# A change to a kernel

A Trainium2 kernel in raw Bass. Each change is traced through the code before it is run; then its result is given, and at the end why.

## The inputs

From the reference program:

~~~python
kernel_name = 'mk_vit_tower_d1_tok_img256_r4_248e32'
~~~

The reference program's inputs, by name, type and shape:

~~~text
x: float32 [32, 64, 64, 64]
L0_tok_ln_q_w: float32 [64]
L0_tok_ln_q_b: float32 [64]
L0_tok_Wq: float32 [64, 64]
L0_tok_ln_kv_w: float32 [64]
L0_tok_ln_kv_b: float32 [64]
L0_tok_Wkv: float32 [128, 64]
L0_tok_proj_w: float32 [64, 64]
L0_tok_proj_b: float32 [64]
L0_attn_Wx: float32 [64, 128]
L0_attn_bx: float32 [128]
L0_attn_Wbc: float32 [64, 256]
L0_attn_bbc: float32 [256]
L0_attn_Wd: float32 [64, 128]
L0_attn_bd: float32 [128]
L0_attn_Wy: float32 [128, 64]
L0_attn_by: float32 [64]
L0_ffn_w1s: float32 [255, 64]
L0_ffn_b1s: float32 [255]
L0_ffn_w2s: float32 [255, 64, 64]
L0_ffn_b2s: float32 [255, 64]
~~~

## The kernel

This version passes the check below. Parts that the changes do not touch are left out, as marked.

~~~python
import numpy as np
import concourse.bass as bass
from concourse import mybir
from contextlib import ExitStack
F32 = mybir.dt.float32
F32R = mybir.dt.float32r
ALU = mybir.AluOpType
ACT = mybir.ActivationFunctionType
AX = mybir.AxisListType
P = 128
B, C, HW = 32, 64, 64
S = 4
TH = HW // S
TOK = TH * TH
NP = S * S
HEADS = 8
HD = C // HEADS
PIX = HW * HW
TILES = B // 2
# ... lines 20 to 27 left out
def front(nc, ctx, banks, x):
    f = {}
    for slot, parts in ((1, (("w_p", (4, N_ST), F32), ("w_d", (2, N_ST), F32), ("w_y", (C,), F32), ("b_p", (5,), F32), ("top_d", (1,), F32), ("top", (1,), F32),
                             ("eps", (1,), F32), ("part_above", (2,), F32), ("xn2", (2, TOK), F32), ("mag", (2 * TOK,), F32), ("decay", (2, 2 * TOK), F32),
                             ("om", (2, 2 * TOK), F32))),
                        (2, (("w1", (256,), F32), ("b1", (256,), F32), ("b1_rest", (256,), F32), ("b1_part", (2, 256), BF16),
                             ("b1_sum", (256,), BF16), ("sq2", (TOK,), F32), ("r2", (TOK,), F32), ("drive", (2 * TOK,), F32), ("states", (2 * TOK,), F32),
# ... lines 35 to 49 left out
    f["proj"] = banks.enter_context(nc.psum_tensor("s_proj", [P, 2, CH], F32))
# ... lines 51 to 57 left out
def half(b):
    return slice(C * b, C * b + C)
def tokenizer(nc, ctx, A, h1, avg, cen, x, f):
    def sb(name, shape, dt=F32):
        return ctx.enter_context(nc.sbuf_tensor(name, shape, dt))
    def bank(name):
        return ctx.enter_context(nc.psum_tensor(name, [P, CH], F32))
    def sem(name):
        return ctx.enter_context(nc.semaphore(name))
# ... lines 67 to 87 left out
    w_in = sb("w_in", [P, 4 * C + 8])
    w_ld, vec = w_in[:, 0:4 * C].rearrange("p (k d) -> p k d", k=4), w_in[:, 4 * C:4 * C + 8]
    w_sc = sb("w_sc", [P, 3, C])
    w_kv = sb("w_kv", [P, 2, C])
    gq = sb("gq", [P, C])
# ... lines 93 to 119 left out
    LO, HI = slice(0, C), slice(C, P)
# ... lines 121 to 125 left out
    def _(sp):
        sp.dma_start(w_in[:, 0:4 * C + 5], A["tok_in"]).then_inc(loaded, 16)
# ... lines 128 to 133 left out
    def _(pool):
# ... lines 135 to 145 left out
        step(g.memset(avg[:, :], 1.0 / C))
        for m in range(2):
            v = avg[:, C * m:C * m + C]
            band(v, 0.0, -C * m, [[0, C]], 1, C * m + C - 1, [[0, C]], -1)
# ... lines 150 to 159 left out
        for e in range(2):
            for b in range(2):
                v = msel[:, e, 16 * e + 8 * b:16 * e + 8 * b + 8]
                step(g.memset(v, 1.0 / C))
                band(v, 0.0, -C * b, [[0, 8]], 1, C * b + C - 1, [[0, 8]], -1)
        step(g.memset(e_sw[:, :, :], 1.0))
        for b in range(2):
            band(e_sw[:, :, C * b:C * b + C], 0.0, C * (1 - b), [[16 * HD, NCH], [1, C]], -HD, HD - 1 - C * (1 - b), [[-16 * HD, NCH], [-1, C]], HD)
    @block.vector
    def _(v):
        nc.vector.memset(eps[:, :], EPS).then_inc(folded, 1)
        def pool_part(i):
            n = LOAD_ORDER[i]
            nc.vector.tensor_reduce(rs2[:, 64 * n:64 * n + 64].rearrange("p (h w) -> p h w", w=TH),
                                    x[:, 0, PART * n:PART * n + PART].rearrange("p (h s w u) -> p h w s u", s=S, w=TH, u=S),
                                    AX.XY, ALU.add).then_inc(done["pooled"] if i == 3 else folded, 1)
        v.wait_ge(masks, CENTRED)
        nc.vector.tensor_scalar(avg_px[:, :], avg[:, :], 1.0 / NP, None, ALU.mult).then_inc(folded, 1)
# ... lines 178 to 184 left out
        nc.vector.tensor_tensor(vec[:, 7:8], b_s[:, 2:3], vec[:, 4:5], ALU.add).then_inc(folded, 1)
    @block.tensor
    def _(pe):
# ... lines 188 to 191 left out
        for h in (LO, HI):
            nc.tensor.matmul(b_k[0][h, 0:3 * C], cen[h, h], w_sc[h, :, :].rearrange("p k d -> p (k d)"), start=True, stop=True)
# ... lines 194 to 197 left out
    def live(t):
        return 0 <= t < TILES
# ... lines 200 to 209 left out
    b_p2, b_d, b_l2 = f["proj"], f["bank_delta"], f["bank_ln2"]
    two = lambda a: a.rearrange("p (b t) -> p b t", b=2)
    @block.sync
    def _(sp):
# ... lines 214 to 222 left out
        for b in range(2):
            sp.dma_start(f["w_p"][half(b), :, :], w).then_inc(loaded, 16)
        sp.dma_start(f["b_p"][:, 0:4], A["scan_biases"]).then_inc(loaded, 16)
        for b in range(2):
            sp.dma_start(f["b_p"][half(b), 4:5], A["L0_attn_by"].rearrange("(c o) -> c o", o=1)).then_inc(loaded, 16)
        sp.dma_start(f["w_y"][:, :], A["L0_attn_Wy"]).then_inc(loaded, 16)
        sp.wait_ge(f["is_zeroed"], ZEROED)
        slot_free(sp, TILES - 2)
        for b in range(2):
            sp.dma_start(f["w_d"][half(b), b, :], w[:, 3, :]).then_inc(loaded, 16)
        for b in range(2):
            sp.dma_start(f["b1"][C * b:C * b + 3, 0:NODES], A["b1r"].broadcast_to([3, NODES])).then_inc(loaded, 16)
            sp.dma_start(f["w1"][half(b), 0:NODES], A["w1T"]).then_inc(loaded, 16)
    @block.scalar
    def _(act):
# ... lines 238 to 256 left out
        def pool_bias(t):
# ... lines 258 to 262 left out
            a.activation(h1[:, TOK * t:TOK * t + TOK], rs2[:, 0:TOK], ACT.Identity, scale=1.0 / NP, bias=vec[:, 7:8]).then_inc(done["pooled_biased"], 1)
# ... lines 264 to 270 left out
        def q_ln(t):
# ... lines 272 to 274 left out
            a.activation(rq[:, :], rq[:, :], ACT.Ln, bias=eps[:, :]).then_inc(done["q_ln"], 1)
# ... lines 276 to 280 left out
        def q_final(t):
# ... lines 282 to 288 left out
            a.activation(q4[:, t % 2, :, :].rearrange("p h (w s) -> p (h w) s", s=S),
                         qs[:, :].rearrange("p (n s) -> p n s", s=1).broadcast_to([P, TOK, S]),
                         ACT.Identity, bias=vec[:, 5:6]).then_inc(done["q_ready"], 1)
# ... lines 292 to 303 left out
        def kv_ln(t):
# ... lines 305 to 307 left out
            a.activation(rkv[:, :], rkv[:, :], ACT.Ln, bias=eps[:, :]).then_inc(done["kv_ln"], 1)
# ... lines 309 to 330 left out
        a.activation(w_sc[:, 0, :], w_ld[:, 0, :], ACT.Identity, scale=vec[:, 0:1]).then_inc(copied, 1)
        a.activation(w_sc[:, 1:3, :], w_ld[:, 1:3, :], ACT.Identity, scale=vec[:, 2:3]).then_inc(copied, 1)
        act.wait_ge(prod, 1)
        a.activation(w_kv[:, :, :], b_k[0][:, C:3 * C].rearrange("p (k d) -> p k d", k=2), ACT.Copy).then_inc(copied, 1)
        a.activation(gq[:, :], b_k[0][:, 0:C], ACT.Identity, scale=C ** -0.5 / NP).then_inc(copied, 1)
        a.activation(vec[:, 6:7], b_s[:, 1:2], ACT.Copy).then_inc(copied, 1)
        a.activation(vec[:, 5:6], b_s[:, 0:1], ACT.Identity, scale=C ** -0.5).then_inc(copied, 1)
# ... lines 338 to 361 left out
        mag, sq2, r2, b_p, eps2 = (f[n] for n in "mag sq2 r2 b_p eps".split())
# ... lines 363 to 366 left out
        a.activation(r2[:, :], b_l2[:, TOK:2 * TOK], ACT.Ln, bias=eps2[:, :]).then_inc(f["is_ln2"], 1)
# ... lines 368 to 371 left out
        a.activation(mag[:, :], b_d[:, :], ACT.Relu, scale=-1.0, bias=f["top_d"][:, :]).then_inc(f["is_below_top"], 1)
        act.wait_ge(f["is_below_top"], 1)
        a.activation(mag[:, :], mag[:, :], ACT.Exp, scale=-1.0, bias=f["top"][:, :]).then_inc(f["is_exp_delta"], 1)
        act.wait_ge(f["is_exp_delta"], 1)
        a.activation(mag[:, :], mag[:, :], ACT.Ln, bias=1.0).then_inc(f["is_softplus"], 1)
# ... lines 377 to 381 left out
        a.activation(f["om"][:, 0, :], f["decay"][:, 0, :], ACT.Identity, scale=-1.0, bias=1.0).then_inc(f["is_one_minus"], 1)
        act.wait_ge(f["is_var2"], 2)
        act.wait_ge(f["is_norm2"], 1)
        a.activation(r2[:, :], b_l2[:, TOK:2 * TOK], ACT.Ln, bias=eps2[:, :]).then_inc(f["is_ln2"], 1)
# ... lines 386 to 390 left out
    def _(pool):
        g = nc.gpsimd
        H2 = TH // 2
        def halve(t, h):
# ... lines 395 to 401 left out
            g.tensor_tensor(half_px[:, s, :, :], v[:, s, 0:2, :], v[:, s, 2:4, :], ALU.add).then_inc(done["px_halved"], 1)
        def quarter(t, h):
# ... lines 404 to 409 left out
            g.tensor_tensor(quarter_px[:, s, :], half_px[:, s, 0, :], half_px[:, s, 1, :], ALU.add).then_inc(done["px_quartered"], 1)
        def fold_rows(t, e):
# ... lines 412 to 418 left out
            g.tensor_tensor(p1, v[:, :, 0:2, :], v[:, :, 2:4, :], ALU.add).then_inc(done["halved"], 1)
        def fold_row(t, e):
# ... lines 421 to 427 left out
            g.tensor_tensor(dst, p1[:, :, :, 0, :], p1[:, :, :, 1, :], ALU.add).then_inc(done["quartered"], 1)
        def fold_pairs(t):
# ... lines 430 to 435 left out
            g.tensor_tensor(pre3[:, :, :], p2[:, :, 0:2], p2[:, :, 2:4], ALU.add).then_inc(done["paired"], 1)
        def fold_last(t):
# ... lines 438 to 442 left out
            g.tensor_tensor(pre4[:, :], pre3[:, :, 0], pre3[:, :, 1], ALU.add).then_inc(done["folded"], 1)
        def part_masks():
# ... lines 445 to 448 left out
            for b in range(2):
                for k in range(2):
                    pool.wait_ge(mask, n)
                    g.affine_select(out=above[:, k:2], in_=above[:, k:2], compare_op=ALU.not_equal, fill=0.0, base=-C * b - k, pattern=[[0, 2 - k]], channel_multiplier=1).then_inc(mask, 1)
# ... lines 453 to 467 left out
    def _(v):
# ... lines 469 to 471 left out
        def pool_last(t):
# ... lines 473 to 478 left out
            d.tensor_reduce(rs2[:, 0:TOK], quarter_px[:, :, :].rearrange("p h (w u) -> p (h w) u", u=S), AX.X, ALU.add).then_inc(done["pooled"], 1)
        def qk_mul(t, n):
# ... lines 481 to 488 left out
            d.tensor_tensor(qk[:, slot(n), :].rearrange("p (h s w) -> p h s w", s=S, w=HW),
                            b_k[n % 2][:, :].rearrange("p (h s w) -> p h s w", s=S, w=HW),
                            q4[:, t % 2, 2 * j:2 * j + 2, :].rearrange("p h (o w) -> p h o w", o=1).broadcast_to([P, 2, S, HW]),
                            ALU.mult).then_inc(done["qk_ready"], 1)
        def va_mul(t, i):
# ... lines 494 to 502 left out
            d.tensor_tensor(va[:, at:at + 3:2, :], spread_bank(t, i)[:, :, :], v_sb[:, t % 2, n:n + 2, :], ALU.mult).then_inc(done["va_ready"], 1)
# ... lines 504 to 512 left out
        hb = lambda a, h: a[:, TH * h:TH * h + TH].rearrange("p (a w u) -> p a w u", a=1, u=1).broadcast_to([P, S, TH, S])
        def scale_scores(t):
# ... lines 515 to 518 left out
            d.tensor_tensor(b_s[:, :], b_s[:, :], rkv[:, :], ALU.mult).then_inc(done["scores_scaled"], 1)
# ... lines 520 to 531 left out
        def sum_exps(t):
# ... lines 533 to 535 left out
            d.tensor_reduce(sm[:, :].rearrange("p (h w) -> p h w", w=TH),
                            b_s[:, :].rearrange("p (h s w u) -> p h w s u", h=2, s=S, u=S), AX.XY, ALU.add).then_inc(done["exp_sum"], 1)
        def scale_exps(t):
# ... lines 539 to 541 left out
            d.tensor_tensor(b_s[:, :], b_s[:, :], rkv[:, :], ALU.mult).then_inc(done["exps_scaled"], 1)
# ... lines 543 to 547 left out
        def weigh(t):
# ... lines 549 to 554 left out
            for h in range(2):
                d.tensor_tensor(hs(a_sb, h), hs(b_s, h), hb(rc, h), ALU.mult).then_inc(done["weights"], 1)
        def q_var(t):
# ... lines 558 to 560 left out
            d.scalar_tensor_tensor(rq[:, :], rq[:, :], -1.0, b_x[:, TOK:2 * TOK], ALU.mult, ALU.add).then_inc(done["q_var"], 1)
        def q_scale(t):
# ... lines 563 to 568 left out
            d.tensor_tensor(qs[:, :], b_x[:, 0:TOK], rq[:, :], ALU.mult).then_inc(done["q_scaled"], 1)
        def finish(t):
# ... lines 571 to 574 left out
            dst = h1[:, TOK * t:TOK * t + TOK]
            d.tensor_tensor(dst, b_x[:, 0:TOK], dst, ALU.add).then_inc(done["h1_ready"], 1)
        def zero_front():
# ... lines 578 to 583 left out
            d.memset(f["w1"][:, NODES:256], 0.0).then_inc(zeroed, 1)
        def delta_limit():
            v.wait_ge(f["is_loaded"], FRONT_LOADS)
            d.tensor_scalar(f["top_d"][:, :], f["b_p"][:, 3:4], -1.0, DELTA_TOP, ALU.mult, ALU.add).then_inc(f["is_negated"], 1)
        def bias_parts():
            b1, rest, part, above, total, parts = (f[n] for n in "b1 b1_rest b1_part part_above b1_sum is_parts".split())
# ... lines 590 to 592 left out
            d.scalar_tensor_tensor(rest[:, :], part[:, 0, :], above[:, 0:1], b1[:, :], ALU.mult, ALU.add).then_inc(parts, 1)
# ... lines 594 to 596 left out
            d.scalar_tensor_tensor(rest[:, :], part[:, 1, :], above[:, 1:2], rest[:, :], ALU.mult, ALU.add).then_inc(parts, 1)
            v.wait_ge(parts, 4)
            d.tensor_copy(total[:, :], rest[:, :]).then_inc(parts, 1)
        def normalise_first(i):
            v.wait_ge(f["is_rstd2"], i + 1)
            d.tensor_tensor(f["xn2"][:, i, :], b_l2[:, 0:TOK], f["r2"][:, :], ALU.mult).then_inc(f["is_norm2"], 1)
        def scan_first():
            om, decay, drive, states, y, b_p = (f[n] for n in "om decay drive states y b_p".split())
            v.wait_ge(f["is_proj_bx"], 1)
            v.wait_ge(f["is_one_minus"], 1)
            d.scalar_tensor_tensor(two(om[:, 0, :]), b_p2[:, :, 0:TOK], b_p[:, 1:2], two(om[:, 0, :]), ALU.add, ALU.mult).then_inc(f["is_gated"], 1)
            v.wait_ge(f["is_gated"], 1)
            d.scalar_tensor_tensor(two(drive[:, :]), b_p2[:, :, TOK:2 * TOK], b_p[:, 0:1], two(om[:, 0, :]), ALU.add, ALU.mult).then_inc(f["is_driven"], 1)
            v.wait_ge(f["is_driven"], 1)
            v.wait_ge(f["is_decayed"], 1)
            for b in range(2):
                s = slice(TOK * b, TOK * b + TOK)
                d.tensor_tensor_scan(states[:, s], decay[:, 0, s], drive[:, s], 0.0, ALU.mult, ALU.add).then_inc(f["is_scanned"], 1)
            v.wait_ge(f["is_scanned"], 2)
            v.wait_ge(f["is_proj_c"], 1)
            d.scalar_tensor_tensor(two(y[:, :]), b_p2[:, :, 0:TOK], b_p[:, 2:3], two(states[:, :]), ALU.add, ALU.mult).then_inc(f["is_gated_y"], 1)
# ... lines 618 to 657 left out
    def _(pe):
        mm = nc.tensor.matmul
# ... lines 660 to 771 left out
        def centre_first(i):
# ... lines 773 to 777 left out
            mm(b_l2[:, 0:TOK], cen[:, :], h1[:, TOK * i:TOK * i + TOK], start=True, stop=True).then_inc(f["is_centred2"], 1)
# ... lines 779 to 790 left out
        def inputs_first():
            pe.wait_ge(done["va_ready"], 4 * TILES)
            pe.wait_ge(f["is_norm2"], 1)
            for at, kind in ((0, 1), (TOK, 0)):
                for b in range(2):
                    j = mm(b_p2[:, b, at:at + TOK], f["w_p"][half(b), kind, :], f["xn2"][half(b), 0, :], start=True, stop=True)
            j.then_inc(f["is_proj_bx"], 1)
        def outputs_first():
            pe.wait_ge(f["is_driven"], 1)
            for b in range(2):
                j = mm(b_p2[:, b, 0:TOK], f["w_p"][half(b), 2, :], f["xn2"][half(b), 0, :], start=True, stop=True)
# ... lines 802 to 857 left out
LEVELS = 8
# ... lines 859 to 861 left out
GRP = 32
# ... lines 863 to 870 left out
CHN, QC = TILES // 2, 8
EARLY_CHUNKS = CHN - 2
EARLY = 16
LATE = NBLK - EARLY
def scan_and_route(nc, ctx, banks, A, h1, avg, cen, f, wt, gid, row0, ident, rows_d):
    def sb(name, shape, dt=F32):
        return ctx.enter_context(nc.sbuf_tensor("r_" + name, shape, dt))
    def sem(name):
        return ctx.enter_context(nc.semaphore("r_" + name))
    w_p, w_d, w_y, b_p, top_d, top, w1, b1_sum, eps = (f[n] for n in "w_p w_d w_y b_p top_d top w1 b1_sum eps".split())
    sq2, r2, xn2, mag, drive, states, y, decay, om, lg = (f[n] for n in "sq2 r2 xn2 mag drive states y decay om lg".split())
    sq3, r3 = (sb(n, [P, TOK]) for n in ("sq3", "r3"))
    xn3, h2 = (sb(n, [P, 2, TOK]) for n in ("xn3", "h2"))
    pay = sb("pay", [P, 2, QC, ROW])
    bits = sb("bits", [P, 2, LEVELS - 1, QC])
    pw = sb("pw", [P, 2, QC, 2])
    right, left = (sb(n, [P, QC]) for n in ("right", "left"))
    grp = sb("grp", [P, QC])
    group_no, region = sb("group_no", [P, GRP]), sb("region", [P, GRP])
    hot = sb("hot", [P, QC + 1, GRP], BF16)
    tri, one = sb("tri", [P, P], BF16), sb("one", [P, P], BF16)
    base = sb("base", [P, 2, GRP])
    rank, slot, slot_i = sb("rank", [P, QC, GRP]), sb("slot", [P, QC]), sb("slot_i", [P, 2, QC], I32)
# ... lines 894 to 901 left out
    def bank(name, n=1):
        return banks.enter_context(nc.psum_tensor("s_" + name, [P, n, CH], F32))
    b_p2, b_d, b_l2, b_g = f["proj"], f["bank_delta"], f["bank_ln2"], bank("logits", 2)
    b_l3, b_t = (bank(n)[:, 0, :] for n in ("ln3", "turn"))
    consts, filled, table, wt_ready = (sem(n) for n in "consts filled table wt_ready".split())
# ... lines 907 to 910 left out
    centred3, squared3, var3, ln3, rstd3, norm3 = (sem(n + "3") for n in "centred squared var ln rstd norm".split())
    y_out, h2_ready = sem("y_out"), sem("h2_ready")
    h_rows, h_kept, x_rows, x_kept, logits, logits_kept = (sem(n) for n in "h_rows h_kept x_rows x_kept logits logits_kept".split())
    chosen, magnitudes, grouped, hot_ready, ranked, ranks_used, rank_hot, slotted, slots_ready, weights, steps, tables_ready = (sem(n) for n in
        "chosen magnitudes grouped hot_ready ranked ranks_used rank_hot slotted slots_ready weights steps tables_ready".split())
# ... lines 916 to 920 left out
    CONST_LN, CONST_ROUTE, CONST_ALL, CONST_TABLE = 2, 9, 13, 21
    COUNT, ENDS, LEAD = (slice(448 + i, 449 + i) for i in range(3))
    def live(c):
        return 0 <= c < CHN
    table_loads, late = [0], {}
    @block.sync
    def _(sp):
# ... lines 928 to 932 left out
        sp.wait_ge(consts, CONST_ALL)
# ... lines 934 to 938 left out
        sp.dma_start(heads[:, 0:(BLK - 1) * ROW], pads.broadcast_to([GRP, (BLK - 1) * ROW])).then_inc(filled, 16)
        w2 = A["w2T"]
        for l in range(6):
            k, side = l // 2, l % 2
            n0, cn = 2 ** l - 1, 2 ** l
            if l == 5:
                ld(wt[half(side), :, k + 1, :], w2[:, n0:n0 + cn, :])
                continue
            r = GRP // cn
            for v in range(cn):
                ld(wt[half(side), v * r:(v + 1) * r, k + 1, :], w2[:, n0 + v:n0 + v + 1, :].broadcast_to([C, r, C]))
        for side in range(2):
            ld(wt[half(side), :, 4, :], w2[:, 63:127, :].rearrange("d (g u) o -> d g u o", u=2)[:, :, side, :])
            for m in range(2):
                ld(wt[half(side), :, 5 + m, :], w2[:, 127:255, :].rearrange("d (g u) o -> d g u o", u=4)[:, :, 2 * m + side, :])
        b2 = A["L0_ffn_b2s"]
        for first, slot in ((PATH0, BIAS_EVEN), (PATH0 + UNITS, BIAS_ODD)):
            for l in range(6):
# ... lines 957 to 959 left out
                ld(wt[q:q + 1, :, slot, :].rearrange("q (v r) o -> q v r o", r=r),
                   b2[n0:n0 + cn, :].rearrange("(q v r) o -> q v r o", q=1, r=1).broadcast_to([1, cn, r, C]))
# ... lines 962 to 969 left out
    def _(pool):
        g = nc.gpsimd
        n = [0]
        def step(ins):
            ins.then_inc(consts, 1)
            n[0] += 1
            pool.wait_ge(consts, n[0])
        step(g.memset(ident[:, :], 0.0))
        step(g.affine_select(out=ident[:, :], in_=ident[:, :], compare_op=ALU.not_equal, fill=1.0, base=0, pattern=[[-1, P]], channel_multiplier=1))
        step(g.memset(hot[:, QC, :], 0.0))
# ... lines 980 to 984 left out
        step(g.memset(one[:, :], 1.0))
# ... lines 986 to 1004 left out
        def path_weights(c):
# ... lines 1006 to 1009 left out
            if c > 1:
                pool.wait_ge(scattered[c % 2], 16 * QC * (c // 2))
            u = lambda k: pay[:, q, :, P0 + 6 + k]
            done(g.iota(pay[:, q, :, ID0:ID0 + 1].bitcast(I32), pattern=[[P, QC], [0, 1]], base=P * QC * c, channel_multiplier=1))
            done(g.tensor_tensor(u(1), pw[:, q, :, 0], bits[:, q, 5, :], ALU.mult))
            done(g.tensor_tensor(right[:, :], pw[:, q, :, 1], bits[:, q, 5, :], ALU.mult))
# ... lines 1016 to 1018 left out
            done(g.tensor_tensor(u(5), right[:, :], bits[:, q, 6, :], ALU.mult))
            pool.wait_ge(weights, m[0])
            done(g.tensor_tensor(u(4), right[:, :], u(5), ALU.subtract))
            done(g.tensor_tensor(u(3), left[:, :], bits[:, q, 6, :], ALU.mult))
# ... lines 1023 to 1025 left out
        def scatter(c, k):
# ... lines 1027 to 1032 left out
            if c < EARLY_CHUNKS - 1:
                if k == 1:
                    pool.wait_ge(decayed, 2 * (c + 2) + 2)
                if k == 2:
                    pool.wait_ge(x_kept, 2 * (c + 1) + 1)
                if k == 3 and live(c + 3):
                    pool.wait_ge(exp_delta, 2 * (c + 3) + 1)
                if k == 4:
                    pool.wait_ge(h2_ready, 2 * (c + 2) + 2)
                if k == 5:
                    pool.wait_ge(logits_kept, 4 * (c + 2) + 1)
# ... lines 1044 to 1053 stand in the diff
    @block.scalar
    def _(act):
        a = nc.scalar
        def square2(c, k):
            if not live(c):
                return
            i = 2 * c + k
            act.wait_ge(centred2, i + 1)
            if i > 0:
                act.wait_ge(var2, i)
            a.activation(sq2[:, :], b_l2[:, 0:TOK], ACT.Square).then_inc(squared2, 1)
        def log_var2(c, k):
# ... lines 1066 to 1071 left out
            a.activation(r2[:, :], b_l2[:, TOK:2 * TOK], ACT.Ln, bias=eps[:, :]).then_inc(ln2, 1)
# ... lines 1073 to 1077 left out
        def delta_kept(c, k):
# ... lines 1079 to 1084 left out
            a.activation(mag[:, :], b_d[:, :], ACT.Relu, scale=-1.0, bias=top_d[:, :]).then_inc(below_top, 1)
        def delta_exp(c, k):
# ... lines 1087 to 1089 left out
            a.activation(mag[:, :], mag[:, :], ACT.Exp, scale=-1.0, bias=top[:, :]).then_inc(exp_delta, 1)
        def soft_plus(c, k):
# ... lines 1092 to 1094 left out
            a.activation(mag[:, :], mag[:, :], ACT.Ln, bias=1.0).then_inc(softplus, 1)
        def decay_exp(c, k):
            if not live(c):
                return
            i = 2 * c + k
            act.wait_ge(softplus, i + 1)
            if i > 1:
                act.wait_ge(scanned, 2 * (i - 1))
            a.activation(decay[:, i % 2, :], mag[:, :], ACT.Exp, scale=-1.0).then_inc(decayed, 1)
        def complement(c, k):
            if not live(c):
                return
            i = 2 * c + k
            act.wait_ge(decayed, i + 1)
# ... lines 1109 to 1123 stand in the diff
            i = 2 * c + k
            act.wait_ge(centred3, i + 1)
            if i > 0:
                act.wait_ge(var3, i)
            a.activation(sq3[:, :], b_l3[:, 0:TOK], ACT.Square).then_inc(squared3, 1)
        def log_var3(c, k):
            if not live(c):
                return
            i = 2 * c + k
            act.wait_ge(var3, i + 1)
            if i > 0:
                act.wait_ge(norm3, i)
            a.activation(r3[:, :], b_l3[:, TOK:2 * TOK], ACT.Ln, bias=eps[:, :]).then_inc(ln3, 1)
# ... lines 1137 to 1141 left out
        def turned_rows(c, k, at):
            return pay[:, c % 2, 4 * k:4 * k + 4, at:at + C].rearrange("p (b f) c -> p f b c", b=2)
        def keep_h(c, k):
            if not live(c):
                return
            act.wait_ge(h_rows, 2 * c + k + 1)
            if c > 1:
                act.wait_ge(scattered[c % 2], 16 * QC * (c // 2))
            a.activation(turned_rows(c, k, H0), b_t[:, 0:TOK].rearrange("p (f b c) -> p f b c", f=2, b=2), ACT.Copy).then_inc(h_kept, 1)
        def keep_x(c, k):
# ... lines 1152 to 1154 left out
            if c > 1:
                act.wait_ge(scattered[c % 2], 16 * QC * (c // 2))
            a.activation(turned_rows(c, k, X0), b_t[:, 0:TOK].rearrange("p (f b c) -> p f b c", f=2, b=2), ACT.Copy).then_inc(x_kept, 1)
        def keep_logits(c, k, b):
# ... lines 1159 to 1164 left out
            a.activation(lg[:, c % 2, n:n + 2, :], b_g[:, b, :].rearrange("p (f n) -> p f n", f=2), ACT.Copy).then_inc(logits_kept, 1)
        def path_mags(c):
# ... lines 1167 to 1170 left out
            if c > 1:
                act.wait_ge(scattered[c % 2], 16 * QC * (c // 2))
                act.wait_ge(weights, 9 * (c - 1))
            a.activation(pay[:, q, :, P0:P0 + 6], lg[:, q, :, 0:6], ACT.Abs).then_inc(magnitudes, 1)
            a.activation(pw[:, q, :, :], lg[:, q, :, 6:8], ACT.Abs).then_inc(magnitudes, 1)
        for t in range(2, CHN + 3):
            recip_std3(t - 3, 1)
            delta_kept(t - 2, 1)
            log_var2(t - 1, 0)
            delta_exp(t - 2, 1)
            recip_std2(t - 1, 0)
# ... lines 1182 to 1188 stand in the diff
            delta_kept(t - 1, 0)
            square3(t - 2, 0)
            keep_x(t - 3, 0)
            square2(t - 1, 1)
            log_var3(t - 2, 0)
            keep_h(t - 3, 1)
            recip_std3(t - 2, 0)
            delta_exp(t - 1, 0)
# ... lines 1197 to 1203 stand in the diff
            keep_logits(t - 2, 0, 0)
            square3(t - 2, 1)
            keep_logits(t - 2, 0, 1)
            if t - 3 < CHN - 1:
                path_mags(t - 3)
            square2(t, 0)
            log_var3(t - 2, 1)
        late["path_mags"] = lambda: path_mags(CHN - 1)
    @block.vector
    def _(v):
        d = nc.vector
        two = lambda a: a.rearrange("p (b t) -> p b t", b=2)
        def normalise2(c, k):
# ... lines 1217 to 1223 left out
            d.tensor_tensor(xn2[:, i % 2, :], b_l2[:, 0:TOK], r2[:, :], ALU.mult).then_inc(norm2, 1)
        def gate(c, k):
# ... lines 1226 to 1230 left out
            d.scalar_tensor_tensor(two(om[:, i % 2, :]), b_p2[:, :, 0:TOK], b_p[:, 1:2], two(om[:, i % 2, :]), ALU.add, ALU.mult).then_inc(gated, 1)
        def drive_in(c, k):
# ... lines 1233 to 1236 left out
            d.scalar_tensor_tensor(two(drive[:, :]), b_p2[:, :, TOK:2 * TOK], b_p[:, 0:1], two(om[:, i % 2, :]), ALU.add, ALU.mult).then_inc(driven, 1)
        def scan(c, k):
# ... lines 1239 to 1242 left out
            v.wait_ge(decayed, i + 1)
            for b in range(2):
                s = slice(TOK * b, TOK * b + TOK)
                d.tensor_tensor_scan(states[:, s], decay[:, i % 2, s], drive[:, s], 0.0, ALU.mult, ALU.add).then_inc(scanned, 1)
        def gate_y(c, k):
            if not live(c):
                return
            i = 2 * c + k
            v.wait_ge(scanned, 2 * i + 2)
            v.wait_ge(proj_c, i + 1)
# ... lines 1253 to 1258 stand in the diff
            i = 2 * c + k
            v.wait_ge(rstd3, i + 1)
            if i > 1:
                v.wait_ge(x_rows, i - 1)
                v.wait_ge(logits, i - 1)
            d.tensor_tensor(xn3[:, i % 2, :], b_l3[:, 0:TOK], r3[:, :], ALU.mult).then_inc(norm3, 1)
        def level(c, l):
            q, s = c % 2, 2 ** (LEVELS - 1 - l) - 1
            if l < 5:
                d.tensor_scalar(bits[:, q, l, :], lg[:, q, :, l], 0.0, float(2 ** (4 - l)), ALU.is_gt, ALU.mult).then_inc(chosen, 1)
            else:
                d.tensor_scalar(bits[:, q, l, :], lg[:, q, :, l], 0.0, None, ALU.is_gt).then_inc(chosen, 1)
            v.wait_ge(chosen, 14 * c + 2 * l + 1)
            d.copy_predicated(lg[:, q, :, l + 1:l + 1 + s], bits[:, q, l, :].rearrange("p (n o) -> p n o", o=1).broadcast_to([P, QC, s]).bitcast(U32),
                              lg[:, q, :, l + 1 + s:l + 1 + 2 * s]).then_inc(chosen, 1)
            v.wait_ge(chosen, 14 * c + 2 * l + 2)
        def choose_top(c):
            if not live(c):
                return
            v.wait_ge(logits_kept, 4 * c + 4)
# ... lines 1279 to 1288 stand in the diff
                return
            q = c % 2
            d.tensor_reduce(grp[:, :], bits[:, q, 0:5, :].rearrange("p l n -> p n l"), AX.X, ALU.add).then_inc(grouped, 1)
            v.wait_ge(grouped, c + 1)
            if c == 0:
                v.wait_ge(consts, CONST_ROUTE)
            else:
                v.wait_ge(ranked, c)
            d.tensor_tensor(hot[:, 0:QC, :], grp[:, :].rearrange("p (n o) -> p n o", o=1).broadcast_to([P, QC, GRP]),
                            group_no[:, :].rearrange("p (o g) -> p o g", o=1).broadcast_to([P, QC, GRP]), ALU.is_equal).then_inc(hot_ready, 1)
        def slots(c):
            if not live(c):
                return
            q = c % 2
            v.wait_ge(ranked, c + 1)
# ... lines 1304 to 1311 stand in the diff
            d.tensor_reduce(slot[:, :], rank[:, :, :], AX.X, ALU.add).then_inc(slotted, 1)
            v.wait_ge(slotted, c + 1)
            d.tensor_copy(slot_i[:, q, :], slot[:, :]).then_inc(slots_ready, 1)
        n = [0]
        def step(ins):
            ins.then_inc(steps, 1)
            n[0] += 1
            v.wait_ge(steps, n[0])
        def count_rows():
            d.tensor_tensor(count[:, :], base[0:1, 0, :], region[0:1, :], ALU.subtract).then_inc(table_part, 1)
        def floor_early():
            v.wait_ge(table_sum, COLUMN[0])
            step(d.tensor_scalar(count_i[:, :], b_d[0:GRP, COUNT], 0.0, None, ALU.add))
            step(d.tensor_scalar(count_i[:, :], count_i[:, :], BLK.bit_length() - 1, None, ALU.logical_shift_right))
            d.tensor_copy(full[:, :], count_i[:, :]).then_inc(table_part, 1)
        def ends_early():
            v.wait_ge(table_part, FLOORED[0])
            d.tensor_scalar(free_blocks[:, :], full[:, :], -1.0, float(REG), ALU.mult, ALU.add).then_inc(table_part, 1)
# ... lines 1330 to 1333 left out
            step(d.tensor_scalar(used[:, :], used[:, :], float(EARLY), 0.0, ALU.add, ALU.max))
            step(d.tensor_tensor(used[:, :], used[:, :], full[:, :], ALU.min))
        def table_early():
            v.wait_ge(table_sum, ROWS_READY[0])
            d.tensor_copy(gid[0:1, 0:EARLY], b_d[0:1, 288:288 + EARLY]).then_inc(tables_ready, 1)
            d.scalar_tensor_tensor(row0[0:1, 0:EARLY], b_d[0:1, 320:320 + EARLY], float(BLK), row_at[:, :], ALU.mult, ALU.add).then_inc(tables_ready, 1)
        def floor_late():
            v.wait_ge(table_sum, COLUMN[1])
            step(d.scalar_tensor_tensor(rest[:, :], used[:, :], -float(BLK), b_t[0:GRP, COUNT], ALU.mult, ALU.add))
            step(d.tensor_scalar(count_i[:, :], rest[:, :], float(BLK - 1), None, ALU.add))
# ... lines 1344 to 1346 left out
            step(d.scalar_tensor_tensor(lead[:, :], blocks[:, :], -float(BLK), b_t[0:GRP, COUNT], ALU.mult, ALU.add))
            d.tensor_scalar(lead[:, :], lead[:, :], float(BLK - 1), None, ALU.add).then_inc(table_part, 1)
        def ends_late():
            v.wait_ge(table_sum, ROWS_READY[0])
            d.tensor_scalar(free_blocks[:, :], blocks[:, :], -1.0, float(REG), ALU.mult, ALU.add).then_inc(table_part, 1)
            v.wait_ge(table_sum, SUMMED[1])
            step(d.tensor_copy(block_end[:, :], b_t[0:GRP, ENDS]))
            d.tensor_scalar(ended[:, :], block_no[:, :], block_end[:, :], None, ALU.is_ge).then_inc(table_part, 1)
            d.tensor_copy(lead_step[:, :], b_t[0:GRP, LEAD]).then_inc(table_part, 1)
        def table_late():
            v.wait_ge(table_sum, ROWS_READY[1])
            d.tensor_scalar(gid[0:1, EARLY:NBLK], b_t[0:1, 0:LATE], float(GRP - 1), None, ALU.min).then_inc(tables_ready, 1)
            step(d.tensor_copy(lead_row[:, :], b_t[0:1, 2 * LATE:3 * LATE]))
            step(d.tensor_tensor(at_block[:, :], b_t[0:1, LATE:2 * LATE], block_no[0:1, :], ALU.add))
# ... lines 1361 to 1366 stand in the diff
            drive_in(t - 2, 1)
            scan(t - 2, 1)
            gate_y(t - 2, 1)
# ... lines 1370 to 1375 stand in the diff
            one_hot(t - 3)
            if early:
                ends_early()
            drive_in(t - 1, 0)
            scan(t - 1, 0)
            normalise3(t - 2, 1)
            gate_y(t - 1, 0)
            if t - 3 < CHN - 1:
                slots(t - 3)
            if t - 3 == EARLY_CHUNKS - 1:
                count_rows()
# ... lines 1387 to 1395 stand in the diff
        mm = nc.tensor.matmul
        def centre2(c, k):
            if not live(c):
                return
            i = 2 * c + k
            if i > 0:
                pe.wait_ge(norm2, i)
            mm(b_l2[:, 0:TOK], cen[:, :], h1[:, TOK * i:TOK * i + TOK], start=True, stop=True).then_inc(centred2, 1)
        def spread2(c, k):
            if not live(c):
# ... lines 1406 to 1408 left out
        def project_bx(c, k):
# ... lines 1410 to 1413 left out
            if i > 0:
                pe.wait_ge(h2_ready, i)
            for at, kind in ((0, 1), (TOK, 0)):
                for b in range(2):
                    j = mm(b_p2[:, b, at:at + TOK], w_p[half(b), kind, :], xn2[half(b), i % 2, :], start=True, stop=True)
            j.then_inc(proj_bx, 1)
        def project_c(c, k):
# ... lines 1421 to 1424 left out
            for b in range(2):
                j = mm(b_p2[:, b, 0:TOK], w_p[half(b), 2, :], xn2[half(b), i % 2, :], start=True, stop=True)
            j.then_inc(proj_c, 1)
        def project_d(c, k):
            if not live(c):
                return
            i = 2 * c + k
            pe.wait_ge(norm2, i + 1)
            if i > 0:
                pe.wait_ge(below_top, i)
            for b in range(2):
                j = mm(b_d[:, TOK * b:TOK * b + TOK], w_d[:, b, :], xn2[:, i % 2, :], start=True, stop=True)
            j.then_inc(proj_d, 1)
        def project_y(c, k):
# ... lines 1439 to 1450 stand in the diff
            i = 2 * c + k
            pe.wait_ge(h2_ready, i + 1)
            if i == 0:
                pe.wait_ge(consts, CONST_LN)
            if k == 1:
                pe.wait_ge(x_kept, i)
            else:
                pe.wait_ge(ranks_used, 2 * c)
            for f in range(2):
                j = nc.tensor.transpose(b_t[:, P * f:P * f + P], h2[:, i % 2, P * f:P * f + P], ident[:, :])
            j.then_inc(h_rows, 1)
        def turn_x(c, k):
# ... lines 1463 to 1465 left out
            pe.wait_ge(norm3, i + 1)
            pe.wait_ge(h_kept, i + 1)
            for f in range(2):
                j = nc.tensor.transpose(b_t[:, P * f:P * f + P], xn3[:, i % 2, P * f:P * f + P], ident[:, :])
            j.then_inc(x_rows, 1)
        def centre3(c, k):
# ... lines 1472 to 1474 left out
            pe.wait_ge(h2_ready, i + 1)
            if i > 0:
                pe.wait_ge(norm3, i)
            mm(b_l3[:, 0:TOK], cen[:, :], h2[:, i % 2, :], start=True, stop=True).then_inc(centred3, 1)
        def spread3(c, k):
            if not live(c):
                return
            pe.wait_ge(squared3, 2 * c + k + 1)
            mm(b_l3[:, TOK:2 * TOK], avg[:, :], sq3[:, :], start=True, stop=True).then_inc(var3, 1)
        def score(c, k):
# ... lines 1485 to 1501 stand in the diff
                return
            pe.wait_ge(hot_ready, c + 1)
            pe.wait_ge(x_kept, 2 * c + 2)
            flat = hot[:, :, :].rearrange("p n g -> p (n g)")
            n = (QC + 1) * GRP
            mm(b_t[:, 0:n], tri[:, :], flat, start=True, stop=False)
            for s in range(1, QC + 1):
                j = mm(b_t[:, GRP * s:n], one[:, :], flat[:, 0:n - GRP * s], start=False, stop=s == QC)
            j.then_inc(ranked, 1)
        def turn_count(last, bank):
            pe.wait_ge(table_part, COUNTED[last])
            if not last:
                pe.wait_ge(consts, CONST_TABLE)
                pe.wait_ge(below_top, 2 * CHN)
            else:
                pe.wait_ge(slots_ready, CHN)
# ... lines 1518 to 1539 left out
        for t in range(2, CHN + 3):
            early = t == EARLY_CHUNKS + 3
# ... lines 1542 to 1570 left out
        late["turn_count"], late["sum"], late["rows"] = lambda: turn_count(1, b_t), sum_late, rows_late
    scan_done = {"b_p2": (h2_ready, 2 * CHN), "b_d": (tables_ready, 2), "b_l2": (norm2, 2 * CHN), "b_g": (logits_kept, 4 * CHN), "b_l3": (norm3, 2 * CHN)}
    return block, (tables_ready, scattered, table, table_loads[0], late, scan_done, (b_p2, b_d, b_l2, b_g, b_l3, b_t))
def mix_blocks(nc, ctx, block, routed, wt, gid, row0, ident, rows_d, out_d):
    def sb(name, shape, dt=F32):
        return ctx.enter_context(nc.sbuf_tensor(name, shape, dt))
    def sem(name):
        return ctx.enter_context(nc.semaphore(name))
# ... lines 1579 to 1582 left out
    xs = sb("m_xs", [P, RING, UNITS, C])
    xsT = sb("m_xsT", [P, RING, KT, P])
    w_cur = sb("m_w_cur", [P, RING, KT + 1, C])
# ... lines 1586 to 1588 left out
    orow = sb("orow", [P, ROWS, C])
    tables_ready, scattered, table, table_loads, late, scan_done, (b_p2, b_d, b_l2, b_g, b_l3, b_t) = routed
    turned = [[b_p2[:, 0, :], b_p2[:, 1, :]], [b_d, b_l2]]
    ob = [b_g[:, i, :] for i in range(2)]
# ... lines 1593 to 1615 left out
    def _(sp):
# ... lines 1617 to 1624 left out
        for q in range(2):
            sp.wait_ge(scattered[q], 16 * QC * EARLY_CHUNKS // 2)
# ... lines 1627 to 1635 left out
    def _(v):
        d = nc.vector
        d.memset(biasT[:, :, :], 0.0).then_inc(kept_p, 1)
        def step(k, j):
            m = TURN * k + j
            for h in range(2):
                if there(m):
# ... lines 1643 to 1647 left out
                    d.tensor_tensor(xs[:, i % RING, :, :], rows[:, i, X0:X0 + C].rearrange("p (o c) -> p o c", o=1).broadcast_to([P, UNITS, C]),
                                    path_w[:, j, PATH0 + UNITS * h:PATH0 + UNITS * h + UNITS].rearrange("p (u o) -> p u o", o=1).broadcast_to([P, UNITS, C]), ALU.mult).then_inc(scaled, 1)
# ... lines 1650 to 1655 left out
            if there(m - 3):
# ... lines 1657 to 1659 left out
                if due(q):
                    v.wait_ge(written[i], 16 * q)
                    v.wait_ge(written[i + 1], 16 * q)
                d.tensor_tensor(orow[:, i:i + 2, :], rb[:, 0:P].rearrange("p (b c) -> p b c", b=2), rows[:, i:i + 2, H0:H0 + C], ALU.add).then_inc(back_kept, 1)
            if there(m - 2):
                v.wait_ge(mixed, m - 1)
                if due(m - 3):
                    v.wait_ge(back, m - 3)
                d.tensor_copy(oT[:, j % 2, :], ob[j % 2][:, 0:P]).then_inc(mixed_kept, 1)
            if not isinstance(m, int):
# ... lines 1670 to 1675 stand in the diff
            if m == 2:
                late["ends"]()
            if m == 3:
                late["table"]()
        steps_of(v, step, 3)
    @block.scalar
    def _(act):
        a = nc.scalar
        act.preload_act_table_set("gelu_and_others")
        act.wait_ge(table, table_loads)
        act.wait_ge(tables_ready, 2)
        def step(k, j):
# ... lines 1688 to 1696 left out
            if isinstance(m, int) and m == -1:
                late["path_mags"]()
# ... lines 1699 to 1722 left out
    def _(pe):
        mm = nc.tensor.matmul
        def step(k, j):
            m = TURN * k + j
            if isinstance(m, int):
                if m == 1:
                    late["turn_count"]()
                if m == 2:
                    late["sum"]()
                if m == 3:
                    late["rows"]()
            for h in range(2):
                if there(m):
# ... lines 1736 to 1739 left out
                    for u in range(4):
                        t = nc.tensor.transpose(turned[h][0][:, P * u:P * u + P], xs[:, i % RING, 2 * u:2 * u + 2, :].rearrange("p a c -> p (a c)"), ident[:, :])
# ... lines 1742 to 1744 left out
                    for u in range(2):
                        t = nc.tensor.transpose(turned[h][1][:, P * u:P * u + P], xs[:, i % RING, 8 + 2 * u:10 + 2 * u, :].rearrange("p a c -> p (a c)"), ident[:, :])
                    t.then_inc(turned_b, 1)
            if there(m):
                pe.wait_ge(weighed, m + 1)
                pe.wait_ge(kept_p, m + 1)
                if isinstance(m, int) and m < EARLY // 2:
                    mm(path_bank(m)[PATHS, 0:P], path_w[:, j, PATHS], ident[:, :], start=True, stop=True).then_inc(turned_p, 1)
                else:
                    nc.tensor.transpose(pb[:, 0:P], path_w[:, j, :], ident[:, :]).then_inc(turned_p, 1)
            if there(m - 1):
# ... lines 1756 to 1762 left out
                for u in range(KT + 1):
                    for h in range(2):
                        data = biasT[:, (j + 1) % 2, :] if u == KT * h else xsT[:, i + h, u - 1 + h, :]
                        t = mm(ob[(j + 1) % 2][C * h:C * h + C, 0:P], w_cur[:, i + h, u, :], data, start=u == 0, stop=u == KT)
                t.then_inc(mixed, 1)
            if there(m - 2):
# ... lines 1769 to 1771 left out
                nc.tensor.transpose(rb[:, 0:P], oT[:, j % 2, :], ident[:, :]).then_inc(back, 1)
# ... lines 1773 to 1790 left out
def program(nc, A, out):
    rows_d = nc.dram_tensor("rows_by_group", ((SPARE + 1) * BLK, ROW), F32, kind="Internal").ap()
    with ExitStack() as top:
        h1, avg, cen = (top.enter_context(nc.sbuf_tensor(n, [P, w], F32)) for n, w in (("h1", TILES * TOK), ("avg", P), ("cen", P)))
# ... lines 1795 to 1797 left out
        with ExitStack() as ctx:
            tokenizer(nc, ctx, A, h1, avg, cen, x, f)
        wt = top.enter_context(nc.sbuf_tensor("wt", [P, GRP, KT + 2, C], F32))
        gid, row0 = (top.enter_context(nc.sbuf_tensor(n, [1, P], I32)) for n in ("gid", "row0"))
        ident = top.enter_context(nc.sbuf_tensor("ident", [P, P], F32))
        with ExitStack() as ctx:
            block, routed = scan_and_route(nc, ctx, banks, A, h1, avg, cen, f, wt, gid, row0, ident, rows_d)
            mix_blocks(nc, ctx, block, routed, wt, gid, row0, ident, rows_d, out)
            banks.close()
def preorder(node=0, level=0):
    if level == LEVELS - 1:
        return [node]
    return [node] + preorder(2 * node + 1, level + 1) + preorder(2 * node + 2, level + 1)
_INS = ["x", "L0_attn_Wy", "L0_attn_by", "L0_ffn_b2s"]
def kernel(**inputs):
# ... lines 1813 to 1826 left out
    out = nc.dram_tensor("out", (TOKENS, C), F32, kind="ExternalOutput").ap()
    program(nc, A, out)
    r = run_bass_kernel_spmd(nc, [{"in_" + n: a for n, a in arrays.items()}], core_ids=[0])
    return r.results[0]["out"].reshape(B, TOK, C)
~~~

## The check

Each version is built for the chip and then run in the instruction-level simulator with its race detector on. The run must end, and the outputs must be finite and agree with the reference within bounds. A version can fail by a data race, a semaphore race, a deadlock, NaN or inf, wrong values, a read of memory that it has not written, or a refusal by the build. The simulator fills memory that was never written with NaN and refuses most reads of bytes that still belong to an earlier tile.

## Change 1, to the kernel above

~~~diff
--- before.py
+++ after.py
@@ -1044,10 +1044,17 @@
                 if k == 7 and live(c + 3):
                     pool.wait_ge(softplus, 2 * (c + 3) + 2)
             g.indirect_dma_start(rows_d, bass.IndirectOffsetOnAxis(ap=slot_i[:, c % 2, k:k + 1], axis=0), pay[:, c % 2, k, :], None).then_inc(scattered[c % 2], 16)
+        def rank_of_group(c):
+            if not 0 <= c < EARLY_CHUNKS:
+                return
+            pool.wait_ge(ranks_used, 2 * c + 2)
+            g.tensor_tensor(rank[:, :, :], rank[:, :, :], hot[:, 0:QC, :], ALU.mult).then_inc(rank_hot, 1)
         ahead = lambda c: QC - 2 if c < EARLY_CHUNKS - 1 else QC
         for c in range(CHN):
             path_weights(c)
             for k in range(ahead(c - 1), QC):
+                if k == QC - 1:
+                    rank_of_group(c)
                 scatter(c - 1, k)
             for k in range(ahead(c)):
                 scatter(c, k)
@@ -1109,15 +1116,6 @@
             if i > 1:
                 act.wait_ge(driven, i - 1)
             a.activation(om[:, i % 2, :], decay[:, i % 2, :], ACT.Identity, scale=-1.0, bias=1.0).then_inc(one_minus, 1)
-        def residual(c, k):
-            if not live(c):
-                return
-            i = 2 * c + k
-            act.wait_ge(y_out, i + 1)
-            if i > 1:
-                act.wait_ge(h_rows, i - 1)
-                act.wait_ge(centred3, i - 1)
-            a.activation(h2[:, i % 2, :], b_p2[:, 0, TOK:2 * TOK], ACT.Identity, bias=b_p[:, 4:5]).then_inc(h2_ready, 1)
         def square3(c, k):
             if not live(c):
                 return
@@ -1182,7 +1180,6 @@
             soft_plus(t - 2, 1)
             keep_logits(t - 3, 1, 1)
             keep_logits(t - 3, 1, 0)
-            residual(t - 2, 0)
             decay_exp(t - 2, 1)
             complement(t - 2, 1)
             keep_h(t - 3, 0)
@@ -1197,7 +1194,6 @@
             soft_plus(t - 1, 0)
             log_var2(t - 1, 1)
             decay_exp(t - 1, 0)
-            residual(t - 2, 1)
             recip_std2(t - 1, 1)
             complement(t - 1, 0)
             keep_x(t - 3, 1)
@@ -1253,6 +1249,15 @@
             if i > 0:
                 v.wait_ge(y_out, i)
             d.scalar_tensor_tensor(two(y[:, :]), b_p2[:, :, 0:TOK], b_p[:, 2:3], two(states[:, :]), ALU.add, ALU.mult).then_inc(gated_y, 1)
+        def residual(c, k):
+            if not live(c):
+                return
+            i = 2 * c + k
+            v.wait_ge(y_out, i + 1)
+            if i > 1:
+                v.wait_ge(h_rows, i - 1)
+                v.wait_ge(centred3, i - 1)
+            d.scalar_tensor_tensor(h2[:, i % 2, :], b_p2[:, 0, TOK:2 * TOK], b_p[:, 4:5], h1[:, TOK * i:TOK * i + TOK], ALU.add, ALU.add).then_inc(h2_ready, 1)
         def normalise3(c, k):
             if not live(c):
                 return
@@ -1279,10 +1284,14 @@
             if c > 1:
                 v.wait_ge(weights, 9 * (c - 1))
             level(c, 0)
+        def choose_next(c):
+            if not live(c):
+                return
+            level(c, 1)
         def choose_rest(c):
             if not live(c):
                 return
-            for l in range(1, LEVELS - 1):
+            for l in range(2, LEVELS - 1):
                 level(c, l)
         def one_hot(c):
             if not live(c):
@@ -1304,8 +1313,13 @@
             d.tensor_tensor(rank[:, :, :], b_t[:, 0:QC * GRP].rearrange("p (n g) -> p n g", g=GRP),
                             base[:, q, :].rearrange("p (o g) -> p o g", o=1).broadcast_to([P, QC, GRP]), ALU.add).then_inc(ranks_used, 1)
             d.tensor_tensor(base[:, 1 - q, :], b_t[:, QC * GRP:(QC + 1) * GRP], base[:, q, :], ALU.add).then_inc(ranks_used, 1)
-            v.wait_ge(ranks_used, 2 * c + 2)
-            d.tensor_tensor(rank[:, :, :], rank[:, :, :], hot[:, 0:QC, :], ALU.mult).then_inc(rank_hot, 1)
+            if c >= EARLY_CHUNKS:
+                v.wait_ge(ranks_used, 2 * c + 2)
+                d.tensor_tensor(rank[:, :, :], rank[:, :, :], hot[:, 0:QC, :], ALU.mult).then_inc(rank_hot, 1)
+        def slots_sum(c):
+            if not live(c):
+                return
+            q = c % 2
             v.wait_ge(rank_hot, c + 1)
             if c > 1:
                 v.wait_ge(scattered[c % 2], 16 * QC * (c // 2))
@@ -1361,6 +1375,7 @@
             step(d.tensor_scalar(at_block[:, :], at_block[:, :], float(SPARE), None, ALU.min))
             d.scalar_tensor_tensor(row0[0:1, EARLY:NBLK], at_block[:, :], float(BLK), lead_row[:, :], ALU.mult, ALU.add).then_inc(tables_ready, 1)
         normalise2(1, 0)
+        residual(0, 0)
         gate(0, 1)
         for t in range(2, CHN + 3):
             early = t == EARLY_CHUNKS + 3
@@ -1370,6 +1385,8 @@
             normalise3(t - 2, 0)
             if early:
                 floor_early()
+            choose_next(t - 3)
+            residual(t - 2, 1)
             choose_rest(t - 3)
             normalise2(t - 1, 1)
             gate(t - 1, 0)
@@ -1387,9 +1404,12 @@
             if early:
                 table_early()
             normalise2(t, 0)
+            if t - 3 < CHN - 1:
+                slots_sum(t - 3)
+            residual(t - 1, 0)
             choose_top(t - 2)
             gate(t - 1, 1)
-        late["slots"] = lambda: slots(CHN - 1)
+        late["slots"], late["slots_sum"] = lambda: slots(CHN - 1), lambda: slots_sum(CHN - 1)
         late["count_rows"], late["floor"], late["ends"], late["table"] = count_rows, floor_late, ends_late, table_late
     @block.tensor
     def _(pe):
@@ -1439,12 +1459,9 @@
             if not live(c):
                 return
             pe.wait_ge(gated_y, 2 * c + k + 1)
-            if 2 * c + k == 0:
-                pe.wait_ge(consts, CONST_LN)
-            i = 2 * c + k
             for b in range(2):
-                mm(b_p2[half(b), 0, TOK:2 * TOK], w_y[:, :], y[:, TOK * b:TOK * b + TOK], start=True, stop=False)
-            mm(b_p2[:, 0, TOK:2 * TOK], ident[:, :], h1[:, TOK * i:TOK * i + TOK], start=False, stop=True).then_inc(y_out, 1)
+                j = mm(b_p2[half(b), 0, TOK:2 * TOK], w_y[:, :], y[:, TOK * b:TOK * b + TOK], start=True, stop=True)
+            j.then_inc(y_out, 1)
         def turn_h(c, k):
             if not live(c):
                 return
@@ -1485,17 +1502,18 @@
             if not live(c):
                 return
             i = 2 * c + k
-            pe.wait_ge(norm3, i + 1)
             if i > 0:
                 pe.wait_ge(logits_kept, 2 * i)
             else:
                 pe.wait_ge(parts, 5)
                 pe.wait_ge(consts, CONST_ROUTE)
+            for b in range(2):
+                mm(b_g[:, b, :].rearrange("p (f n) -> p f n", f=2), one[half(b), :], b1_sum[half(b), :].rearrange("p (o n) -> p o n", o=1).broadcast_to([C, 2, 256]),
+                   start=True, stop=False)
+            pe.wait_ge(norm3, i + 1)
             for f in range(2):
                 for b in range(2):
-                    mm(b_g[:, b, 256 * f:256 * f + 256], xn3[half(b), i % 2, P * f:P * f + P], w1[half(b), :], start=True, stop=False)
-                for b in range(2):
-                    j = mm(b_g[:, b, 256 * f:256 * f + 256], one[half(b), :], b1_sum[half(b), :], start=False, stop=True)
+                    j = mm(b_g[:, b, 256 * f:256 * f + 256], xn3[half(b), i % 2, P * f:P * f + P], w1[half(b), :], start=False, stop=f == 1)
             j.then_inc(logits, 1)
         def ranks(c):
             if not live(c):
@@ -1670,6 +1688,7 @@
                 return
             if m == 0:
                 late["slots"]()
+                late["slots_sum"]()
                 late["count_rows"]()
             if m == 1:
                 late["floor"]()
~~~

### Trace

1. Hunks in order.
 - Pool: new `rank_of_group(c)` writes `rank` and reads `hot`. It waits on `ranks_used`, increments `rank_hot`, and is called before `scatter(c - 1, 7)`.
 - ScalarE: `residual` and its two calls are removed.
 - VectorE: new `residual` reads `b_p2` bank 0, `b_p[:, 4:5]` and `h1`, and writes `h2`.
 - VectorE: `choose_next` takes level 1, and `choose_rest` starts at 2.
 - VectorE: `slots` keeps the `rank` and `base` writes. Its wait and multiply now stand under `c >= EARLY_CHUNKS`. `slots_sum` takes the rest.
 - VectorE call order: `residual(0, 0)`, `choose_next`, `residual(t - 2, 1)`, `slots_sum(t - 3)`, `residual(t - 1, 0)`, and a late `slots_sum`.
 - TensorE: `project_y` loses the identity matmul and the `CONST_LN` wait. `score` puts a bias matmul per bank first.
 - Mix block: `late["slots_sum"]()` follows `late["slots"]()`.

2. Constants: TILES = 16, so CHN = 8, QC = 8 and EARLY_CHUNKS = 6. Does every early chunk get its Pool multiply? `ahead(c - 1)` is 6 for c - 1 < 5, so for c = 0..5 the loop runs k = 6, 7 and calls `rank_of_group(c)` at k = 7. For c = 6, `ahead(5)` is 8 and the range is empty. For c = 7, `ahead(6)` is 8 as well. Pool therefore multiplies chunks 0..5 and VectorE chunks 6 and 7. `rank_hot` reaches c + 1 for each c.

3. Can two engines race on `rank_hot`? VectorE's first increment belongs to chunk 6. Before it, `slots_sum(5)` has run `v.wait_ge(rank_hot, c + 1)` with value 6, so all six Pool increments have landed. Closed by that wait.

4. Is the Pool operand legal and ordered? `rank` and `hot` are SBUF tensors, so Pool touches no PSUM. `pool.wait_ge(ranks_used, 2 * c + 2)` covers both vector increments of chunk c, the `rank` write being the first. `hot` was consumed by `ranks(c)` after `hot_ready`, and `slots(c)` waited on `ranked`, so the `hot` write is behind that chain too. `one_hot(c + 1)` overwrites `hot` only in the next vector trip, after `slots_sum(c)` has waited on `rank_hot`.

5. Could Pool and VectorE wait on each other? At t = c + 3, `slots_sum(c)` needs Pool past `path_weights(c)` and `scatter(c - 1, 6)`. The earlier `scatter(c - 1, 4)` waits `h2_ready` 2(c + 1) + 2, which is `residual(t - 2, 1)` in the same vector trip, before `slots_sum`. `scatter(c - 1, 5)` waits `logits_kept` 4(c + 1) + 1, which ScalarE reaches within its own trip t. `path_weights` needs `path_mags(c)`, at the end of ScalarE trip t. VectorE's `normalise3(t - 2, 1)` already needs `recip_std3` from the start of ScalarE trip t + 1, so `path_mags(c)` comes first. `scatter(c - 1, 7)`, with its later `softplus` wait, is issued after the multiply. No cycle shows in the printed lines.

6. Does moving `residual` close a cycle? Counts run i = 0 before the loop, then i = 1 and 2 at t = 2, then 3 and 4, so `h2_ready` stays monotone. `project_bx(i)` waits `h2_ready` i, and `gate` follows each `residual` on VectorE, so `y_out` was already needed before that gate. `residual(t - 1, 0)` needs `h_rows` from `turn_h(t - 2, 0)`, which waits `ranks_used` 2(t - 2), supplied by `slots(t - 3)` earlier in the trip. The PE call order is left out, but these dependencies do not turn back on `choose_top` or `choose_rest`.

7. Is `residual` legal and numerically equal? It has one PSUM tensor input, an SBUF pointer scalar and SBUF `h1`, so it stays within the Trainium skill's one-PSUM-input rule for VectorE (PSUM page). (y + bias) + h1 replaces y + h1 + bias. `project_y` now writes two disjoint partition halves, each with its own start, and no accumulation continues. `turn_h` keeps its own `CONST_LN` wait for `ident`.

8. Does `score` accumulate correctly? For each b, the bias matmul covers all 512 columns of bank b with start=True. The f = 0 and f = 1 matmuls then add to columns 0:256 and 256:512 with start=False. Their bits are set by the first matmul, so both halves add. The `logits_kept` wait stands before the first write. `one` and `b1_sum` are covered at i = 0 by `CONST_ROUTE` and `parts`.

9. Which waits left VectorE with the moved multiply? The old `slots` ran `v.wait_ge(ranks_used, 2 * c + 2)` for every c, right after the `base[:, 1 - q, :]` write. That wait also completed the `base` write for whatever followed. It now runs only for c >= 6. What reads `base` next for c < 6? For `slots(c + 1)`, `slots_sum(c)` lies between. It waits `rank_hot` c + 1, which Pool increments only after `ranks_used` 2c + 2, so that reader is ordered.

10. One other reader exists: `count_rows`. The loop says `slots(t - 3)` and then `if t - 3 == EARLY_CHUNKS - 1: count_rows()`. At t = 8, c = 5 and q = 1. `slots(5)` issues `d.tensor_tensor(base[:, 1 - q, :], ...).then_inc(ranks_used, 1)`, which writes `base[:, 0, :]`. `5 >= EARLY_CHUNKS` is false, so no wait follows. `count_rows` next issues `d.tensor_tensor(count[:, :], base[0:1, 0, :], region[0:1, :], ALU.subtract)`. It reads the slice just written, and its definition holds no wait.

11. Does VectorE queue order save it? The Trainium skill's VectorE page says the pipeline drain does not make a same-engine read after write safe: with no semaphore between consecutive ops, stale data was measured. `slots_sum(5)`, with the indirect wait, comes later in trip 8, after `count_rows`. The Pool wait on `ranks_used` does not hold VectorE. Nothing orders the pair, on any schedule.

12. The late copy: `late["slots"]()` for c = 7 takes the `c >= EARLY_CHUNKS` branch and waits 16, and `late["slots_sum"]()` follows. The late `count_rows` is ordered. The hazard is the t = 8 call only.

13. Weighing: Pool handoff, residual move and score reorder close. The unguarded read of `base[0:1, 0, :]` by `count_rows` at t = 8 is certain in program order and is met before any late-stage effect. The forecast is a data race reported on `base` between two consecutive VectorE instructions.

Verdict before the run: it fails with a data race (chance of passing: 6 in 100).

### Result

The version failed with a data race.

~~~text
RaceCondition: Single-core race (core 0)
READ(r_base) without proper synchronization with prior op WRITE(r_base) which is DVE instruction #670, but this READ is only synchronized with DVE instructions through #666.
Prior Instruction I-6370 : DVE TensorTensor out=[dt.float32@r_base_set:[[64, 128], [1, 32]]] in=[dt.float32@s_turn_set+256:[[512, 128], [1, 32]], dt.float32@r_base_set+32:[[64, 128], [1, 32]]] op=AluOpType.add  update:S[r_ranks_used]++1
Current Instruction I-6371 : DVE TensorTensor out=[dt.float32@r_count_set:[[32, 1], [1, 32]]] in=[dt.float32@r_base_set:[[64, 1], [1, 32]], dt.float32@r_region_set:[[32, 1], [1, 32]]] op=AluOpType.subtract  update:S[r_table_part]++1
~~~

## Trying a fix

Step 10 found this fault. The message pairs `r_base` write I-6370, DVE instruction #670, which increments `r_ranks_used`, with `count_rows` read I-6371, synchronized only through #666. The repair tried here makes VectorE wait for `ranks_used` 12 before the t = 8 `count_rows`; the late call is covered.

~~~diff
--- before.py
+++ after.py
@@ -1401,4 +1401,5 @@
                 slots(t - 3)
             if t - 3 == EARLY_CHUNKS - 1:
+                v.wait_ge(ranks_used, 2 * EARLY_CHUNKS)
                 count_rows()
             if early:
~~~

After `slots(5)` the semaphore `ranks_used` has received exactly 2 * 6 = 12 increments, the last from the `base[:, 0, :]` write, so the wait completes it before the read. Both increments are issued earlier on VectorE itself, so the wait closes no cycle. Pool keeps its multiply. The remaining risk is a later fault that the stop at I-6371 hid, in the late `slots_sum` or the last chunks; the printed lines show none. Chance of passing: 88 in 100.

The patched version passed the check.

The pass confirms that waiting for `ranks_used` 12 before the t = 8 `count_rows` is enough, and that no further fault shows; the patched version was not run on a chip. The patch cures the fault. It gives up only the overlap between the tail of `slots(5)` and `count_rows`, a pair that has to be ordered anyway. Pool keeps its multiply. The same wait at the end of `slots`, for chunk 5, is another place the code shows.

## Why change 1 failed

A same-engine read after write on VectorE needs a semaphore wait between the two, direct or through another engine as in step 9, or an explicit drain. The message shows the missing order for this pair, and the Trainium skill's VectorE page agrees: the pipeline drain does not make such a pair safe. Before the change, the wait in front of VectorE's own multiply protected `count_rows` as well. The two ops are adjacent with 32 elements per partition, so a chip would likely be harmed too (not run).

The trace in hindsight. The forecast was right, by the real cause. Steps 9 to 11 decided it, and they hold. Step 6 rests partly on left-out lines, as it says of the PE call order, and step 5 on "No cycle shows in the printed lines"; the patched version keeps those moves, so its pass settles both doubts for the simulator.

To carry over. When a change moves an instruction to another engine and takes its wait along, list every earlier access that the wait also completed, and check each later conflicting access on the old engine, including one called only in a single trip such as `count_rows`.
